# A change to a kernel

A Trainium2 kernel in raw Bass. Each change is traced through the code before it is run; then its result is given, and at the end why.

## The inputs

From the reference program:

~~~python
kernel_name = 'mk_decoder_preln_d1_seqx_r4_ae3bd0'
~~~

The reference program's inputs, by name, type and shape:

~~~text
x: float32 [8, 256, 256]
ctx_1024: float32 [8, 77, 256]
mask_BxSxS2_bk1: bool [8, 256, 77]
L0_attn_W_q: float32 [256, 256]
L0_attn_W_k: float32 [256, 256]
L0_attn_W_v: float32 [256, 256]
L0_attn_W_o: float32 [256, 256]
L0_xattn_W_Q: float32 [256, 1024]
L0_xattn_W_K: float32 [256, 1024]
L0_xattn_W_V: float32 [256, 1024]
L0_xattn_W_O: float32 [1024, 256]
L0_ffn_W_fc: float32 [1024, 256]
L0_ffn_b_fc: float32 [1024]
L0_ffn_A_fc: float32 [16, 256]
L0_ffn_B_fc: float32 [1024, 16]
L0_ffn_W_proj: float32 [256, 1024]
L0_ffn_b_proj: float32 [256]
L0_ffn_A_proj: float32 [16, 1024]
L0_ffn_B_proj: float32 [256, 16]
~~~

## The kernel

This version passes the check below. Parts that the changes do not touch are left out, as marked.

~~~python
from contextlib import ExitStack
import numpy as np
import concourse.bass as bass
from concourse import mybir
P = 128
F32 = mybir.dt.float32
F32R = mybir.dt.float32r
BF16 = mybir.dt.bfloat16
U8 = mybir.dt.uint8
ALU = mybir.AluOpType
ACT = mybir.ActivationFunctionType
AX_X = mybir.AxisListType.X
# ... lines 13 to 18 left out
def decoder_layer(nc, x, ctxT, mask, wqT, wkT, wvT, woT, wQ, wK, wV, wO, wfcT, bfc, Afc, BfcT,
                  wpjT, bpj, Apj, BpjT, cos, sin, out):
    NB, T, D = x.shape
    QT = T // P
    KD = D // P
    H = 16
    DH = D // H
    HH = H // 2
    HI = DH // 2
# ... lines 28 to 36 left out
    STK = 3 * DH
    SX = STK + 2
    SCALE = float(DH) ** -0.5
    XSCALE = float(DX) ** -0.5
    with ExitStack() as ctx:
        def sb(name, shape, dt=F32):
            return ctx.enter_context(nc.sbuf_tensor(name, shape, dt))
        def sem(name):
            return ctx.enter_context(nc.semaphore(name))
        bank = ctx.enter_context(nc.psum_tensor("banks", [P, 8, 512], F32))
# ... lines 47 to 70 left out
        xaT = pair("xaT", [P, KD, T])
        rot = sb("rot", [P, 2, 2, T])
        rot_s = pair("rot_s", [P, 2, 2, T])
# ... lines 74 to 77 left out
        q_stack = sb("q_stack", [P, HH, T], F32R)
        k_stack = sb("k_stack", [P, HH, T], F32R)
# ... lines 80 to 103 left out
        c2 = pair("c2", [P, 2, T])
        LOAD = KD * XD
        work = sb("work", [P, max(2 * LOAD, 4 * T + 16 * S2 + 3 * QT * D)])
        o = 4 * T
        p2T = work[0:S2, 0:o].rearrange("p (h t) -> p h t", t=T)
        gl = work[:, 0:o].rearrange("p (r a t) -> p r a t", r=2, t=T)
# ... lines 110 to 114 left out
        NS = NB * S2
# ... lines 116 to 126 left out
        VR = len(v_stage)
        wmax = sb("wmax", [P, 2])
# ... lines 129 to 134 stand in the diff
        raw_ld = [sem(f"raw{r}_ld") for r in range(2)] + [sem(f"raw{r}_reld") for r in range(2)]
        w_hi, w_lo = sem("w_hi"), sem("w_lo")
        kx_ps, kx_hi, kx_lo, kx_st = sem("kx_ps"), sem("kx_hi"), sem("kx_lo"), sem("kx_st")
        vx_ps, vx_ok, vx_st = sem("vx_ps"), sem("vx_ok"), [sem(f"vx_st{r}") for r in range(VR)]
        lora_up_ld, lora_down_ld, lora_ps = sem("lora_up_ld"), sem("lora_down_ld"), sem("lora_ps")
        wmax_ok, wmax_all, wstep = sem("wmax_ok"), sem("wmax_all"), sem("wstep")
        waited_sp, waited_dve, waited_pool = sem("waited_sp"), sem("waited_dve"), sem("waited_pool")
        x_ld, xres_ld = sem("x_ld"), sem("xres_ld")
        lna_st, lna_mv, lna_rs, xn_a_ok = sem("lna_st"), sem("lna_mv"), sem("lna_rs"), sem("xn_a_ok")
# ... lines 144 to 150 stand in the diff
        u_ok, ut_ps, rca_ok, att_ok = sem("u_ok"), sem("ut_ps"), sem("rca_ok"), sem("att_ok")
        atT_ps, att_hi, att_lo = sem("atT_ps"), sem("att_hi"), sem("att_lo")
        lna_ve, lnb_ve = sem("lna_ve"), sem("lnb_ve")
        o_ps, x1_ok = sem("o_ps"), sem("x1_ok")
        lnb_st, lnb_mv, lnb_rs, xn_b_ok = sem("lnb_st"), sem("lnb_mv"), sem("lnb_rs"), sem("xn_b_ok")
        xbT_ps, xbT_hi, xbT_lo = sem("xbT_ps"), sem("xbT_hi"), sem("xbT_lo")
        mask_ld, mask_ok, k2_ld, v2_ld = sem("mask_ld"), sem("mask_ok"), sem("k2_ld"), sem("v2_ld")
        q2_ps, q2_hi, q2_lo = sem("q2_ps"), sem("q2_hi"), sem("q2_lo")
        s2_ps, mx2_ok, sub_ok, e2_ok = sem("s2_ps"), sem("mx2_ok"), sem("sub_ok"), sem("e2_ok")
        sm2_ok, rc2_ok, nrm_ok = sem("sm2_ok"), sem("rc2_ok"), sem("nrm_ok")
        t2_ps, p2T_ok, c2_ps, c2_hi, c2_lo = (sem(n) for n in ("t2_ps", "p2T_ok", "c2_ps", "c2_hi", "c2_lo"))
        o2_ps, x2_ok, x2b_ok = sem("o2_ps"), sem("x2_ok"), sem("x2b_ok")
        fc_ps, gl_ok, hid_hi, hid_lo = sem("fc_ps"), sem("gl_ok"), sem("hid_hi"), sem("hid_lo")
        y_ps, y_ok, y_st = sem("y_ps"), sem("y_ok"), sem("y_st")
        def shifted_banks(a, g):
            ring = (0,) if isinstance(a, int) and a == 0 else (0, 5)
            return len(ring), ring[g % len(ring)]
        def elements(first, step):
            def run(eng):
# ... lines 170 to 173 left out
                    step(i, i - 1, i + 1, i + 2)
                step(NB - 2, NB - 3, NB - 1, None)
# ... lines 176 to 182 stand in the diff
                    [v.rearrange("p k n -> p (k n)") for v in wk2],
                    [v[:, 0:KD * NS] for v in k2]] + [
# ... lines 185 to 190 left out
        def load_raw(eng, k, *views):
            if k >= 2:
                eng.wait_ge(w_lo, k - 1)
# ... lines 194 to 197 left out
        def rows(w):
            return w.rearrange("(k p) n -> p k n", p=P)
        @block.sync
        def _(sp):
            sp.dma_start(x_in[:], x[0].rearrange("(q p) d -> p q d", p=P)).then_inc(x_ld, 16)
            load_raw(sp, QKV_W, *[(tiles(QKV_W, 3 * D)[:, :, j * D:(j + 1) * D], rows(w))
                              for j, w in enumerate((wqT, wkT, wvT))])
            load_raw(sp, WK_W, (tiles(WK_W, XD), rows(wK)))
            sp.dma_start(cos_t[:], cos).then_inc(const_ld, 16)
            sp.dma_start(sin_t[:], sin).then_inc(const_ld, 16)
            sp.dma_start(bfc_t[:], bfc).then_inc(const_ld, 16)
            sp.dma_start(bpj_t[:], bpj.broadcast_to([P, D])).then_inc(const_ld, 16)
            def load_x(n):
# ... lines 211 to 231 stand in the diff
                    sp.wait_ge(k2_zero, 1)
                sp.wait_ge(mask_ok, b)
                sp.sem_inc(waited_sp, 1)
                sp.dma_start(mask_u8[:], mask[b].rearrange("(q p) s -> p q s", p=P)).then_inc(mask_ld, 16)
                sp.wait_ge(s2_ps, 4 * b)
                sp.sem_inc(waited_sp, 1)
                for piece in range(2):
                    for p in range(2):
                        dst = k2[piece][64 * p:64 * p + DX, 0:XM * PAIR].bitcast(F32)
                        sp.dma_start(
                            dst.rearrange("p (m a s) -> p m a s", a=2, s=S2)[:, :, p, :],
                            k2_dram[piece, 64 * p:64 * p + DX].rearrange("p m (b s) -> p m b s", s=S2)[:, :, b, :]
                        ).then_inc(k2_ld, 16)
            def context_values(b):
                if isinstance(b, int) and b == 0:
                    for r in range(VR):
                        sp.wait_ge(vx_st[r], V_STORES[r])
                    sp.wait_ge(lora_ps, 2)
                sp.wait_ge(c2_ps, 4 * b)
                sp.sem_inc(waited_sp, 1)
# ... lines 252 to 259 stand in the diff
                    sp.dma_start(x_res[:], x[a].rearrange("(q p) d -> p q d", p=P)).then_inc(xres_ld, 16)
# ... lines 261 to 274 stand in the diff
            pool.memset(ident[:], 0.0)
            pool.memset(causal_qk[:], 0.0).then_inc(const_ok, 1)
# ... lines 277 to 286 left out
            pool.memset(v_aug[:, :, :, DH:DH + 1], 1.0).then_inc(const_ok, 1)
            pool.memset(k_stack[:].bitcast(F32), 1.0).then_inc(const_ok, 1)
# ... lines 289 to 292 left out
            def start_b():
                def store_keys(c):
                    m, count = K_GROUPS[c]
                    pool.wait_ge(kx_lo, 2 * (m + count))
                    for piece in range(2):
                        pool.dma_start(k2_dram[piece, :, m:m + count, :],
                                       k_stage[c][piece][:, 0:count].bitcast(F32)).then_inc(kx_st, 16)
# ... lines 300 to 303 left out
                load_raw(pool, WO_W, (tiles(WO_W, D), rows(woT)))
                pool.dma_start(x2[0:R, 0, :], Afc).then_inc(lora_up_ld, 16)
                pool.dma_start(lora_b, BfcT).then_inc(lora_up_ld, 16)
                load_raw(pool, WO2_W, (tiles(WO2_W, D), rows(wO)))
                load_raw(pool, FC_W, (tiles(FC_W, F), rows(wfcT)))
# ... lines 309 to 321 left out
                pool.dma_start(v2[0:R, :], Apj).then_inc(lora_down_ld, 16)
                load_raw(pool, WQ_W, (tiles(WQ_W, XD), rows(wQ)))
# ... lines 324 to 335 stand in the diff
                pool.wait_ge(ve_ok, n + 1)
                pool.tensor_tensor(rs[:], rs[:], half_a[:], ALU.pow).then_inc(rs_ok, 1)
# ... lines 338 to 342 left out
            def causal(a, g):
                pool.wait_ge(p_ok, HH * a + g + 1)
                pool.sem_inc(waited_pool, 1)
# ... lines 346 to 356 left out
                last.then_inc(x2b_ok, 1)
            def first():
                inverse_deviation(rs_a, lna_ve, lna_rs, 0)
                load_raw(pool, CTX_W, (tiles(CTX_W, NS), rows(ctxT)))
                load_raw(pool, WV_W, (tiles(WV_W, XD), rows(wV)))
# ... lines 362 to 374 stand in the diff
                    causal(a, 0)
                    causal(a, 1)
# ... lines 377 to 381 left out
                if M:
                    inverse_deviation(rs_a, lna_ve, lna_rs, m)
                if A:
                    for g in range(4, HH):
                        causal(a, g)
                if B:
# ... lines 388 to 396 stand in the diff
                    pool.wait_ge(y_ok, b + 1)
                    pool.dma_start(out[b].rearrange("(q p) d -> p q d", p=P), y).then_inc(y_st, 16)
# ... lines 399 to 401 left out
        def _(pe):
# ... lines 403 to 408 left out
            def keys(m):
                if m == 0:
                    pe.wait_ge(w_lo, CTX_W + 1)
                for half in range(2):
# ... lines 413 to 415 left out
                    for k in range(KD):
                        mm = product(bank[:, 3 + n % 4, 0:HS], both(wk2, slice(None), k, slice(m * P, m * P + P)),
# ... lines 418 to 420 left out
            def values2(t):
                if t == 0:
                    pe.wait_ge(w_lo, WV_W + 1)
                    pe.wait_ge(kx_lo, 2 * XM)
                rows = min(P, NS - t * P)
                for half in range(2):
# ... lines 427 to 429 left out
                    for k in range(KD):
                        mm = product(bank[0:rows, 3 + n % 4, :], both(ctx_s, slice(None), k, slice(t * P, t * P + rows)),
# ... lines 432 to 434 left out
            def lora_up():
                pe.wait_ge(vx_ok, 2 * VT)
                pe.wait_ge(lora_up_ld, 16 * 2)
                for k in range(KD):
                    for half in range(2):
                        mm = pe.matmul(bank[:, 3 + 2 * k + half, :], x2[0:R, 0, k * P:(k + 1) * P],
                                       lora_b[:, half * 512:(half + 1) * 512], start=True, stop=True)
                mm.then_inc(lora_ps, 1)
            def lora_down():
                pe.wait_ge(lora_down_ld, 16 * 2)
                pe.wait_ge(wstep, 6)
                for m in range(FM):
                    mm = pe.matmul(bank[:, 3 + m // 2, (m % 2) * D:(m % 2 + 1) * D], v2[0:R, m * P:(m + 1) * P],
                                   x2[0:R, 1, :], start=True, stop=True)
# ... lines 449 to 466 stand in the diff
                                     both(wqkv, slice(None), k, slice(w * D + j * P, w * D + (j + 1) * P)),
                                     both(xaT, slice(None), k), k == 0, k == KD - 1)
                mm.then_inc(qk_ps, 1)
            def project_v(a):
                pe.wait_ge(trig, 2 * a + 1)
                for q in range(QT):
                    for k in range(KD):
# ... lines 474 to 483 stand in the diff
                    pe.wait_ge(v_ok, a + 1)
                    pe.wait_ge(s_max, H * a + 1)
                else:
                    pe.wait_ge(s_max, H * a + 2 * g - 1)
                banks = ((2 * g) % 3, (2 * g + 1) % 3)
                for bk in banks:
                    pe.matmul(bank[:, bk, P:3 * P], ident_bf[:], causal_qk[:].rearrange("p a n -> p (a n)"),
                              start=True, stop=False, skip_group_check=True)
                for q in (1, 0):
                    for p in range(2):
                        rows = slice(64 * p, 64 * p + STK)
                        keys_q = (q + 1) * P
                        mm = pe.matmul(halves(banks[p])[:, 1 - q, 0:keys_q], q_stack[rows, g, q * P:(q + 1) * P],
                                       k_stack[rows, g, 0:keys_q], start=False, stop=(q == 0), skip_group_check=True)
                mm.then_inc(s_ps, 1)
            def transpose_max(a):
                pe.wait_ge(m_split, 3 * a + 3)
                for q in range(QT):
                    mm = pe.transpose(bank[0:32, 0, q * P:(q + 1) * P],
                                      mneg_s[:, 1 - q].rearrange("p a c h -> p (a c h)").bitcast(F32), ident[:])
                mm.then_inc(mT_ps, 1)
            def shifted(a, g):
                if g == 0:
                    pe.wait_ge(shift_ld, 16 * 2 * (a + 1))
                ring, bk = shifted_banks(a, g)
                if g >= ring:
                    pe.wait_ge(p_ok, HH * a + g + 1 - ring)
                for k in (1, 0):
                    for p in range(2):
                        rows = slice(64 * p, 64 * p + SX)
                        mm = pe.matmul(halves(bk + p)[:, 1 - k, k * P:T], k_stack[rows, g, k * P:(k + 1) * P],
                                       q_stack[rows, g, k * P:T], start=(k == 1), stop=(k == 0), skip_group_check=True)
                mm.then_inc(st_ps, 1)
            def weigh(a, g):
                pe.wait_ge(causal_ok, HH * a + 2 * g + 2)
                if g == 0:
                    pe.wait_ge(v_ok, a + 1)
                if g == 2:
                    pe.wait_ge(u_ok, 2 * a + 1)
# ... lines 523 to 529 left out
                mm.then_inc(pv_ps, 1)
            def turn_a(a):
                pe.wait_ge(u_ok, 2 * a + 2)
# ... lines 533 to 535 left out
                mm.then_inc(ut_ps, 1)
            def turn_back_a(a):
                pe.wait_ge(att_ok, a + 1)
# ... lines 539 to 551 left out
            def transpose_b(b, n):
                pe.wait_ge(xn_b_ok, 2 * b + n + 1)
                for k in range(KD):
                    for q in range(QT):
                        mm = pe.transpose(bank[:, 7 * n, k * T + q * P:k * T + (q + 1) * P],
                                          xn_b[:, q, k * P:(k + 1) * P], ident[:])
                mm.then_inc(xbT_ps, 1)
            def queries(b, g):
                if g == 0:
                    pe.wait_ge(xbT_hi, 2 * b + 1)
                    pe.wait_ge(xbT_lo, 2 * b + 1)
                    pe.wait_ge(gl_ok, 4 * b)
                for c in range(2):
                    m = 2 * g + c
                    for k in range(KD):
                        mm = product(halves(3 + g)[:, c, :], both(wq2, slice(None), k, slice(m * P, (m + 1) * P)),
                                     both(xbT, slice(None), k), k == 0, k == KD - 1)
                mm.then_inc(q2_ps, 1)
# ... lines 570 to 621 left out
            def hidden(b, g):
                if g == 0:
                    pe.wait_ge(xbT_hi, 2 * b + 2)
                    pe.wait_ge(xbT_lo, 2 * b + 2)
                    pe.wait_ge(c2_lo, 4 * b + 4)
                for c in range(2):
                    m = 2 * g + c
                    for k in range(KD):
                        mm = product(halves(3 + g)[:, c, :], both(wfc, slice(None), k, slice(m * P, (m + 1) * P)),
                                     both(xbT, slice(None), k), k == 0, k == KD - 1)
                mm.then_inc(fc_ps, 1)
            def project_down(b, g):
                pe.wait_ge(hid_lo, 4 * b + g + 1)
                for c in range(2):
                    m = 2 * g + c
                    for q in range(QT):
                        mm = product(halves(7)[:, q, :], both(hid, slice(None), m, slice(q * P, (q + 1) * P)),
                                     both(wpj, slice(None), m), m == 0 and q == 0, m == FM - 1,
                                     skip_group_check=True)
                if g == 3:
                    mm.then_inc(y_ps, 1)
            def first():
                pe.wait_ge(const_ok, 7)
                transpose_a(0)
                pe.wait_ge(w_lo, QKV_W + 1)
# ... lines 647 to 655 stand in the diff
                    queries(b, 3)
                if A and not B:
# ... lines 658 to 707 stand in the diff
                if A:
# ... lines 709 to 716 stand in the diff
                    output2(b, 3)
# ... lines 718 to 725 stand in the diff
                    transpose_b(b, 1)
                if A:
# ... lines 728 to 733 left out
                if B:
                    hidden(b, 0)
# ... lines 736 to 738 left out
                    weigh(a, 3)
                if B:
# ... lines 741 to 769 stand in the diff
            def split_hi(k):
                act.wait_ge(raw_sem[k], raw_count[k])
                if k == WQ_W:
                    act.wait_ge(vx_ps, 2 * VT)
                if k == WO2_W:
                    act.wait_ge(kx_st, 16 * 2 * len(K_GROUPS))
                if k == FC_W:
                    act.wait_ge(wstep, 6)
                if k == PJ_W:
                    act.wait_ge(wstep, 12)
                act.activation(split_to[k][0], raw_of[k], ACT.Copy).then_inc(w_hi, 1)
            def keys(m):
                for half in range(2):
                    n = 2 * m + half
                    act.wait_ge(kx_ps, n + 1)
                    act.activation(k_stage[m // KG][0][:, m % KG, half * HS:(half + 1) * HS], bank[:, 3 + n % 4, 0:HS],
                                   ACT.Copy).then_inc(kx_hi, 1)
# ... lines 787 to 793 stand in the diff
                    n = 2 * t + half
                    act.wait_ge(vx_ps, n + 1)
                    act.activation(v_stage[t % VR][0:rows, half * 512:(half + 1) * 512], bank[0:rows, 3 + n % 4, :],
                                   ACT.Copy).then_inc(vx_ok, 1)
            def copy(dst, src, done):
                act.activation(dst, src, ACT.Copy).then_inc(done, 1)
# ... lines 800 to 823 stand in the diff
                else:
                    act.wait_ge(pv_ps, 4 * a + g // 2 - 1)
                bk = shifted_banks(a, g)[1]
# ... lines 827 to 836 stand in the diff
            def attention_hi(a):
                act.wait_ge(atT_ps, a + 1)
                copy(attn_s[0].rearrange("p k t -> p (k t)"), bank[:, 0, :], att_hi)
            def xbT_part(b, n):
                act.wait_ge(xbT_ps, 2 * b + n + 1)
                act.wait_ge(fc_ps if n == 0 else q2_ps, 4 * b + 4 * n)
                copy(xbT[0][:].rearrange("p k t -> p (k t)"), bank[:, 7 * n, :], xbT_hi)
            def queries(b, g):
                act.wait_ge(q2_ps, 4 * b + g + 1)
                if g == 0:
                    act.wait_ge(y_ps, b)
                copy(q2[0][:, 2 * g:2 * g + 2], halves(3 + g), q2_hi)
# ... lines 849 to 851 left out
            def probabilities2(b, g):
# ... lines 853 to 857 left out
                copy(p2T.rearrange("p (c a) t -> p c (a t)", c=2), bank[0:S2, 5:7, :], p2T_ok)
            def context_hi(b, g):
                act.wait_ge(c2_ps, 4 * b + g + 1)
                act.wait_ge(o2_ps, 4 * b + g)
                copy(c2[0][:], halves(5), c2_hi)
            def hidden(b, g):
                act.wait_ge(fc_ps, 4 * b + g + 1)
                if g == 0:
                    act.wait_ge(c2_ps, 4 * b + 4)
                    act.wait_ge(s2_ps, 4 * b + 4)
                if g >= 2:
                    act.wait_ge(hid_lo, 4 * b + g - 1)
                for c in range(2):
                    m = 2 * g + c
                    last = act.activation(gl[:, g % 2, c, :], halves(3 + g)[:, c, :], ACT.Gelu,
                                          bias=bfc_t[:, m:m + 1])
                last.then_inc(gl_ok, 1)
                act.wait_ge(gl_ok, 4 * b + g + 1)
                copy(hid[0][:, 2 * g:2 * g + 2], gl[:, g % 2], hid_hi)
            def first():
# ... lines 878 to 893 stand in the diff
                    probabilities2(b, 0)
# ... lines 895 to 901 left out
                if A and not B:
                    for pr in range(XM // 2):
                        keys(pr)
                    split_hi(WV_W)
                    split_hi(WO_W)
# ... lines 907 to 912 left out
                if A:
# ... lines 914 to 961 stand in the diff
            def split_lo(k):
                dve.wait_ge(w_hi, k + 1)
                dve.tensor_tensor(split_to[k][1], raw_of[k], split_to[k][0].bitcast(F32),
                                  ALU.subtract).then_inc(w_lo, 1)
# ... lines 966 to 989 left out
            def keys(m):
                for half in range(2):
# ... lines 992 to 994 left out
                    dve.tensor_tensor(lo, bank[:, 3 + n % 4, 0:HS], hi.bitcast(F32), ALU.subtract).then_inc(kx_lo, 1)
            def statistics(src, st, mv, rs, sems, ve_ok, n):
# ... lines 997 to 1001 left out
                dve.sem_inc(waited_dve, 1)
# ... lines 1003 to 1014 left out
            def low(dst, src, hi, done):
                dve.tensor_tensor(dst, src, hi.bitcast(F32), ALU.subtract).then_inc(done, 1)
# ... lines 1017 to 1021 left out
            def norm_a(a):
                dve.wait_ge(xaT_ps, a)
# ... lines 1024 to 1036 stand in the diff
                    last = dve.tensor_tensor(dst, halves(2 - w),
                                             table[:].rearrange("p t -> p () t").broadcast_to([P, 2, T]), ALU.mult)
                last.then_inc(trig, 1)
            def maxima(a, h):
                if h % 2 == 0:
                    dve.wait_ge(s_ps, HH * a + h // 2 + 1)
                if h == 0:
                    dve.wait_ge(m_split, 3 * a)
                dve.tensor_reduce(mneg[:, :, h % 2, h // 2], bank[:, h % 3, 0:3 * P].rearrange("p (c n) -> p c n", n=P),
                                  AX_X, ALU.max, negate=True).then_inc(s_max, 1)
            def split_max(a):
                dve.wait_ge(s_max, H * a + H)
# ... lines 1049 to 1053 left out
                low(mneg_s[:, :, :, 1, :], mneg[:, 1:3], mneg_s[:, :, :, 0, :], m_split)
            def attention(a):
                dve.wait_ge(ut_ps, a + 1)
                u = bank[:, 0:QT, :].rearrange("p q (h e) -> p q h e", h=H)
                dve.reciprocal(rc_a[:], u[:, :, :, DH]).then_inc(rca_ok, 1)
                dve.wait_ge(rca_ok, a + 1)
                for q in range(QT):
                    last = dve.tensor_tensor(attn[:, q, :].rearrange("p (h d) -> p h d", h=H), u[:, q, :, 0:DH],
                                             rc_a[:, q].rearrange("p h -> p h ()").broadcast_to([P, H, DH]), ALU.mult)
                last.then_inc(att_ok, 1)
# ... lines 1064 to 1085 left out
            def xbT_part(b, n):
                dve.wait_ge(xbT_hi, 2 * b + n + 1)
                low(xbT[1][:].rearrange("p k t -> p (k t)"), bank[:, 7 * n, :],
                    xbT[0][:].rearrange("p k t -> p (k t)"), xbT_lo)
            def queries(b, g):
                dve.wait_ge(q2_hi, 4 * b + g + 1)
                low(q2[1][:, 2 * g:2 * g + 2], halves(3 + g), q2[0][:, 2 * g:2 * g + 2], q2_lo)
# ... lines 1093 to 1111 left out
            def context_lo(b, g):
                dve.wait_ge(c2_hi, 4 * b + g + 1)
                low(c2[1][:], halves(5), c2[0][:], c2_lo)
# ... lines 1115 to 1118 left out
            def hidden_lo(b, g):
                dve.wait_ge(hid_hi, 4 * b + g + 1)
                low(hid[1][:, 2 * g:2 * g + 2], gl[:, g % 2], hid[0][:, 2 * g:2 * g + 2], hid_lo)
# ... lines 1122 to 1126 left out
            def first():
                statistics_a(0)
                norm_a(0)
                xaT_part(0)
                split_lo(QKV_W)
# ... lines 1132 to 1143 stand in the diff
                    softmax2(b, 0)
                if A and not B:
                    for pr in range(XM // 2):
                        keys(pr)
                    split_lo(WV_W)
                    split_lo(WO_W)
# ... lines 1150 to 1155 left out
                if B:
                    sums2(b, 0)
                    queries(b, 3)
# ... lines 1159 to 1200 left out
                if A:
                    maxima(a, 15)
# ... lines 1203 to 1210 stand in the diff
                    norm_b(b, 1)
                    xbT_part(b, 1)
                if A and not B:
                    add_lora(0, FC_W)
                    split_lo(WO2_W)
                    split_lo(FC_W)
                if M:
                    statistics_a(m)
                    norm_a(m)
                if A and not B:
                    split_lo(WQ_W)
                    largest(1, PJ_W)
                    scale(1, PJ_W)
# ... lines 1224 to 1251 stand in the diff
IN_ORDER = ["x", "ctxT", "mask", "wqT", "wkT", "wvT", "woT", "wQ", "wK", "wV", "wO", "wfcT", "bfc", "Afc", "BfcT",
            "wpjT", "bpj", "Apj", "BpjT", "cos", "sin"]
def rotary_tables(tokens, head_width, repeat):
# ... lines 1255 to 1261 stand in the diff
           L0_ffn_W_proj, L0_ffn_b_proj, L0_ffn_A_proj, L0_ffn_B_proj):
    import concourse.bacc as bacc
    from concourse.bass_utils import run_bass_kernel_spmd
    H = 16
    nb, tokens, d = x.shape
# ... lines 1267 to 1274 stand in the diff
        "mask": np.asarray(mask_BxSxS2_bk1),
        "wqT": rotary_order(L0_attn_W_q), "wkT": rotary_order(L0_attn_W_k),
        "wvT": np.asarray(L0_attn_W_v).T, "woT": np.asarray(L0_attn_W_o).T,
        "wQ": L0_xattn_W_Q, "wK": L0_xattn_W_K, "wV": L0_xattn_W_V, "wO": L0_xattn_W_O,
        "wfcT": np.asarray(L0_ffn_W_fc).T, "bfc": np.asarray(L0_ffn_b_fc).reshape(f // P, P).T,
        "Afc": L0_ffn_A_fc, "BfcT": np.asarray(L0_ffn_B_fc).T,
        "wpjT": np.asarray(L0_ffn_W_proj).T, "bpj": np.asarray(L0_ffn_b_proj).reshape(1, d),
        "Apj": L0_ffn_A_proj, "BpjT": np.asarray(L0_ffn_B_proj).T, "cos": cos, "sin": sin,
# ... lines 1283 to 1285 left out
    for name in IN_ORDER:
        a = np.ascontiguousarray(laid[name])
        arrays[f"in_{name}"] = a
        args.append(nc.dram_tensor(f"in_{name}", a.shape, mybir.dt.from_np(a.dtype), kind="ExternalInput").ap())
    out = nc.dram_tensor("out_y", x.shape, F32, kind="ExternalOutput").ap()
# ... lines 1291 to 1293 left out
~~~

## The check

Each version is built for the chip and then run in the instruction-level simulator with its race detector on. The run must end, and the outputs must be finite and agree with the reference within bounds. A version can fail by a data race, a semaphore race, a deadlock, NaN or inf, wrong values, a read of memory that it has not written, or a refusal by the build. The simulator fills memory that was never written with NaN and refuses most reads of bytes that still belong to an earlier tile. The race detector takes semaphore waits and drains, with what follows from them, as order. Queue order serves between TensorE's matmuls and transposes, except in the row-tile case below; on another engine it does not order a compute instruction's write after an earlier compute instruction's read, whatever the distance. It also counts as data races, when nothing orders them, two engines on one PSUM bank and 32-partition quadrant, reads included; two matmuls from different row tiles of one tiling mode into one bank and quadrant; and two Pool instructions in which different Q7 cores both read or both write the same 16 partitions, the cores being counted from each operand's start partition. A wait on an engine's compute instruction covers its earlier compute instructions. Most reads of SBUF or PSUM bytes last written under another tensor's name are refused, padding included.

## Change 1, to the kernel above

~~~diff
--- before.py
+++ after.py
@@ -129,6 +129,7 @@
         wscale = sb("wscale", [P, 2])
         winv = sb("winv", [P, 2])
         k2_dram = nc.dram_tensor("k2_dram", [2, P, XM, NS], F32, kind="Internal").ap()
+        rot_dram = nc.dram_tensor("rot_dram", [2, 2, 2, P, T], F32, kind="Internal").ap()
         v2_dram = nc.dram_tensor("v2_dram", [NS, XD], F32, kind="Internal").ap()
         block = ctx.enter_context(nc.Block())
         const_ld, const_ok, k2_zero = sem("const_ld"), sem("const_ok"), sem("k2_zero")
@@ -144,7 +145,7 @@
         xaT_ps, xaT_hi, xaT_lo = sem("xaT_ps"), sem("xaT_hi"), sem("xaT_lo")
         qk_ps, v_ps, v_ok = sem("qk_ps"), sem("v_ps"), sem("v_ok")
         trig, rot_ok, rot_hi, rot_lo = sem("trig"), sem("rot_ok"), sem("rot_hi"), sem("rot_lo")
-        stack_ld, shift_ld = sem("stack_ld"), sem("shift_ld")
+        rot_st, stack_ld, shift_ld = sem("rot_st"), sem("stack_ld"), sem("shift_ld")
         s_ps, s_max = sem("s_ps"), sem("s_max")
         m_split, mT_ps, mT_ok = sem("m_split"), sem("mT_ps"), sem("mT_ok")
         st_ps, p_ok, pv_ps, causal_ok = sem("st_ps"), sem("p_ok"), sem("pv_ps"), sem("causal_ok")
@@ -176,7 +177,7 @@
                 step(NB - 1, NB - 2, None, None)
                 step(None, NB - 1, None, None)
             return run
-        N_CONST = 5
+        STACK_DMAS = 8
         QKV_W, WK_W, CTX_W, WV_W, WO_W, WO2_W, FC_W, WQ_W, PJ_W = range(9)
         K_GROUPS = [(g, min(KG, XM - g)) for g in range(0, XM, KG)]
         split_to = [[v[:].rearrange("p k n -> p (k n)") for v in wqkv],
@@ -211,21 +212,27 @@
                 sp.wait_ge(xn_a_ok, n)
                 sp.sem_inc(waited_sp, 1)
                 sp.dma_start(x_in[:], x[n].rearrange("(q p) d -> p q d", p=P)).then_inc(x_ld, 16)
-            def stacks(n):
-                for w, (stack, order) in enumerate(((q_stack, (0, 0, 1)), (k_stack, (0, 1, 0)))):
-                    if w == 0:
-                        sp.wait_ge(st_ps, HH * n)
+            def store_rotated(n):
+                sp.wait_ge(stack_ld, 16 * STACK_DMAS * n)
+                sp.sem_inc(waited_sp, 1)
+                for w in range(2):
                     for piece, done in ((0, rot_hi), (1, rot_lo)):
                         sp.wait_ge(done, 2 * n + w + 1)
-                        for c in range(3):
-                            if order[c] != piece:
-                                continue
-                            for p in range(2):
-                                for j in range(2):
-                                    row = 64 * p + c * DH + j * HI
-                                    sp.dma_start(stack[row:row + HI, :, :].bitcast(F32),
-                                                 rot_s[piece][64 * p:64 * p + 64, w, j, :].bitcast(F32)
-                                                 ).then_inc(stack_ld, 16)
+                        sp.sem_inc(waited_sp, 1)
+                        sp.dma_start(rot_dram[w, piece].rearrange("j x t -> x j t"),
+                                     rot_s[piece][:, w].bitcast(F32)).then_inc(rot_st, 16)
+            def stacks(n):
+                sp.wait_ge(rot_st, 16 * 4 * (n + 1))
+                sp.sem_inc(waited_sp, 1)
+                sp.wait_ge(st_ps, HH * n)
+                sp.sem_inc(waited_sp, 1)
+                for w, (stack, pieces, one) in enumerate(((q_stack, 0, 2 * DH), (k_stack, DH, 0))):
+                    rows = rot_dram[w].rearrange("c j (i g p) t -> p (c j i) g t", g=HH, p=2)
+                    for p in range(2):
+                        at = 64 * p + pieces
+                        sp.dma_start(stack[at:at + 2 * DH, :, :].bitcast(F32), rows[p]).then_inc(stack_ld, 16)
+                        at = 64 * p + one
+                        sp.dma_start(stack[at:at + DH, :, :].bitcast(F32), rows[p, 0:DH]).then_inc(stack_ld, 16)
             def context(b):
                 if isinstance(b, int) and b == 0:
                     sp.wait_ge(kx_st, 16 * 2 * len(K_GROUPS))
@@ -252,8 +259,12 @@
                 sp.dma_start(v2, v2_dram.rearrange("(b s) n -> b s n", s=S2)[b]).then_inc(v2_ld, 16)
             def first():
                 load_x(1)
+                store_rotated(0)
                 stacks(0)
+                store_rotated(1)
             def step(a, b, n, m):
+                if n is not None and b is not None:
+                    store_rotated(n)
                 if a is not None:
                     sp.wait_ge(x1_ok, a)
                     sp.sem_inc(waited_sp, 1)
@@ -261,14 +272,14 @@
                     if m is not None:
                         load_x(m)
                     sp.wait_ge(mT_ok, a + 1)
+                    sp.sem_inc(waited_sp, 1)
                     for p in range(2):
                         sp.dma_start(q_stack[64 * p + STK:64 * p + SX, :, :].bitcast(F32),
                                      mnegT[p * H:(p + 1) * H, :].bitcast(F32)).then_inc(shift_ld, 16)
                     context(a)
+                    context_values(a)
                 if n is not None:
                     stacks(n)
-                if a is not None:
-                    context_values(a)
             elements(first, step)(sp)
         @block.gpsimd
         def _(pool):
@@ -324,12 +335,14 @@
                 load_raw(pool, PJ_W, (tiles(PJ_W, D), rows(wpjT)))
             def rotate(a, w):
                 pool.wait_ge(trig, 2 * a + w + 1)
-                if w == 0:
-                    pool.wait_ge(ut_ps, a)
+                if w == 0 and not (isinstance(a, int) and a < 2):
+                    pool.wait_ge(ut_ps, a - 1)
                 pool.tensor_tensor(rot[:, w, 0, :], tcos[:, 0, :], tsin[:, 1, :], ALU.subtract)
                 pool.tensor_tensor(rot[:, w, 1, :], tcos[:, 1, :], tsin[:, 0, :], ALU.add).then_inc(rot_ok, 1)
                 pool.wait_ge(rot_hi, 2 * a + w + 1)
                 pool.wait_ge(rot_ok, 2 * a + w + 1)
+                if w == 0 and not (isinstance(a, int) and a == 0):
+                    pool.wait_ge(rot_st, 16 * 4 * a)
                 pool.tensor_tensor(rot_s[1][:, w], rot[:, w], rot_s[0][:, w].bitcast(F32),
                                    ALU.subtract).then_inc(rot_lo, 1)
             def inverse_deviation(rs, ve_ok, rs_ok, n):
@@ -362,13 +375,17 @@
                 rotate(0, 0)
                 rotate(0, 1)
                 inverse_deviation(rs_a, lna_ve, lna_rs, 1)
+                rotate(1, 0)
+                rotate(1, 1)
                 start_b()
             def step(a, b, n, m):
                 A, B, N, M = (e is not None for e in (a, b, n, m))
+                if B and N:
+                    rotate(n, 0)
+                    rotate(n, 1)
                 if B:
                     normalise(b, 0)
                     normalise(b, 1)
-                if B:
                     normalise(b, 2)
                     normalise(b, 3)
                 if A:
@@ -388,9 +405,6 @@
                     residual_bias(b)
                 if A and not B:
                     quantiser(1)
-                if N:
-                    rotate(n, 0)
-                    rotate(n, 1)
                 if A:
                     inverse_deviation(rs_b, lnb_ve, lnb_rs, 2 * a)
                 if B:
@@ -449,18 +463,19 @@
                 mm.then_inc(lora_ps, 1)
             def transpose_a(a):
                 pe.wait_ge(xn_a_ok, a + 1)
+                if isinstance(a, int) and a == 1:
+                    pe.wait_ge(trig, 2)
                 for k in range(KD):
                     for q in range(QT):
-                        mm = pe.transpose(bank[:, 2, k * T + q * P:k * T + (q + 1) * P],
+                        mm = pe.transpose(bank[:, 1, k * T + q * P:k * T + (q + 1) * P],
                                           xn_a[:, q, k * P:(k + 1) * P], ident[:])
                 mm.then_inc(xaT_ps, 1)
             def project(a, w):
                 if w == 0:
                     pe.wait_ge(xaT_hi, a + 1)
                     pe.wait_ge(xaT_lo, a + 1)
-                    pe.wait_ge(u_ok, 2 * a)
-                else:
-                    pe.wait_ge(att_ok, a)
+                    if not (isinstance(a, int) and a == 0):
+                        pe.wait_ge(v_ok, a)
                 for j in range(2):
                     for k in range(KD):
                         mm = product(halves(2 - w)[:, j, :],
@@ -474,10 +489,10 @@
                         mm = product(halves(2)[:, q, :], both(xaT, slice(None), k, slice(q * P, (q + 1) * P)),
                                      both(wqkv, slice(None), k, slice(2 * D, 3 * D)), k == 0, k == KD - 1)
                 mm.then_inc(v_ps, 1)
-            def scores(a, g):
+            def scores(a, g, rotated):
                 if g == 0:
-                    pe.wait_ge(stack_ld, 16 * 24 * (a + 1))
-                    pe.wait_ge(trig, 2 * a + 2)
+                    pe.wait_ge(stack_ld, 16 * STACK_DMAS * (a + 1))
+                    pe.wait_ge(trig, 2 * rotated)
                     if not (isinstance(a, int) and a == 0):
                         pe.wait_ge(xbT_lo, 2 * a - 1)
                 elif g == 1:
@@ -647,9 +662,19 @@
                 project(0, 0)
                 project(0, 1)
                 project_v(0)
+                transpose_a(1)
+                project(1, 0)
+                project(1, 1)
             def step(a, b, n, m):
                 A, B, N, M = (e is not None for e in (a, b, n, m))
-                if B:
+                if A:
+                    rotated = n + 1 if N else a + 1
+                if B:
+                    if N:
+                        project(n, 0)
+                    transpose_b(b, 0)
+                    if N:
+                        project(n, 1)
                     for g in range(3):
                         queries(b, g)
                     scores2(b, 0)
@@ -658,50 +683,50 @@
                     for pr in range(XM):
                         keys(pr)
                 if A:
-                    scores(a, 0)
+                    scores(a, 0, rotated)
                 if B:
                     scores2(b, 1)
                 if A:
-                    scores(a, 1)
+                    scores(a, 1, rotated)
                 if A and not B:
                     values2(0)
                 if B:
                     transpose2(b, 0)
                 if A:
-                    scores(a, 2)
+                    scores(a, 2, rotated)
                 if A and not B:
                     values2(1)
                 if B:
                     weigh2(b, 0)
                     scores2(b, 2)
                 if A:
-                    scores(a, 3)
+                    scores(a, 3, rotated)
                 if A and not B:
                     values2(2)
                 if B:
                     transpose2(b, 1)
                     output2(b, 0)
                 if A:
-                    scores(a, 4)
+                    scores(a, 4, rotated)
                 if B:
                     weigh2(b, 1)
                     scores2(b, 3)
                 if A:
-                    scores(a, 5)
+                    scores(a, 5, rotated)
                 if A and not B:
                     values2(3)
                 if B:
                     transpose2(b, 2)
                     output2(b, 1)
                 if A:
-                    scores(a, 6)
+                    scores(a, 6, rotated)
                 if B:
                     weigh2(b, 2)
                 if A and not B:
                     for v in range(4, VT):
                         values2(v)
                 if A:
-                    scores(a, 7)
+                    scores(a, 7, rotated)
                 if B:
                     transpose2(b, 3)
                     output2(b, 2)
@@ -709,8 +734,6 @@
                     transpose_max(a)
                 if B:
                     weigh2(b, 3)
-                if N:
-                    transpose_a(n)
                 if A and not B:
                     lora_up()
                 if B:
@@ -718,8 +741,6 @@
                 if A:
                     for g in range(3):
                         shifted(a, g)
-                    if N:
-                        pe.wait_ge(xaT_lo, n + 1)
                     weigh(a, 0)
                     shifted(a, 3)
                 if B:
@@ -741,29 +762,23 @@
                     hidden(b, 1)
                 if A:
                     turn_a(a)
-                if N:
-                    project(n, 0)
+                if B:
+                    hidden(b, 2)
                 if A:
                     turn_back_a(a)
-                if N:
-                    project(n, 1)
-                if B:
-                    hidden(b, 2)
+                if B:
                     hidden(b, 3)
                 if A:
                     output_a(a)
                 if N:
                     project_v(n)
-                if B:
-                    project_down(b, 0)
-                    project_down(b, 1)
-                if A:
-                    if not B:
-                        pe.wait_ge(w_lo, PJ_W + 1)
-                    transpose_b(a, 0)
-                if B:
-                    project_down(b, 2)
-                    project_down(b, 3)
+                if M:
+                    transpose_a(m)
+                if B:
+                    for g in range(4):
+                        project_down(b, g)
+                if A and not B:
+                    pe.wait_ge(w_lo, PJ_W + 1)
             elements(first, step)(pe)
         @block.scalar
         def _(act):
@@ -787,7 +802,7 @@
             def values2(t):
                 rows = min(P, NS - t * P)
                 if t == 1:
-                    act.wait_ge(rot_lo, 2)
+                    act.wait_ge(rot_lo, 4)
                 if t >= VR:
                     act.wait_ge(vx_st[t % VR], 16 * (t // VR))
                 for half in range(2):
@@ -800,24 +815,26 @@
             def xaT_part(a):
                 act.wait_ge(xaT_ps, a + 1)
                 act.wait_ge(v_ps, a)
-                copy(xaT[0][:].rearrange("p k t -> p (k t)"), bank[:, 2, :], xaT_hi)
+                copy(xaT[0][:].rearrange("p k t -> p (k t)"), bank[:, 1, :], xaT_hi)
             def values(a):
                 act.wait_ge(v_ps, a + 1)
                 act.wait_ge(pv_ps, 4 * a)
                 copy(v_aug[:, :, :, 0:DH], halves(2).rearrange("p q (h d) -> p q h d", h=H), v_ok)
             def rotated(a, w):
                 act.wait_ge(rot_ok, 2 * a + w + 1)
+                if w == 0 and not (isinstance(a, int) and a == 0):
+                    act.wait_ge(rot_st, 16 * 4 * a)
                 copy(rot_s[0][:, w], rot[:, w], rot_hi)
             def maxima(a):
                 act.wait_ge(mT_ps, a + 1)
                 act.wait_ge(shift_ld, 32 * a)
                 copy(mnegT[:], bank[0:32, 0, 0:T], mT_ok)
-            def exponentials(a, g):
+            def exponentials(a, g, rotated):
                 act.wait_ge(st_ps, HH * a + g + 1)
                 if g < 4:
                     if g == 0:
                         act.wait_ge(pv_ps, 4 * a)
-                        act.wait_ge(rot_ok, 2 * a + 2)
+                        act.wait_ge(rot_ok, 2 * rotated)
                         if isinstance(a, int) and a == 0:
                             for r in range(2, VR):
                                 act.wait_ge(vx_st[r], V_STORES[r])
@@ -827,10 +844,10 @@
                 n = 2 * g % 8
                 act.activation(probs[:, n:n + 2, :], bank[:, bk:bk + 2, P:4 * P], ACT.Exp,
                                scale=SCALE).then_inc(p_ok, 1)
-            def unnormalised(a, c):
+            def unnormalised(a, c, rotated):
                 act.wait_ge(pv_ps, 4 * a + 2 * c + 2)
                 if c == 0:
-                    act.wait_ge(rot_lo, 2 * a + 2)
+                    act.wait_ge(rot_lo, 2 * rotated)
                     if isinstance(a, int) and a == 0:
                         act.wait_ge(vx_st[1], V_STORES[1])
                 copy(unnorm[:, 2 * c:2 * c + 2], halves(2), u_ok)
@@ -878,16 +895,27 @@
                 xaT_part(0)
                 split_hi(QKV_W)
                 split_hi(WK_W)
-                split_hi(CTX_W)
                 rotated(0, 0)
                 rotated(0, 1)
                 values(0)
+                xaT_part(1)
+                split_hi(CTX_W)
+                rotated(1, 0)
+                rotated(1, 1)
                 act.wait_ge(const_ld, 16 * 4)
             def step(a, b, n, m):
                 A, B, N, M = (e is not None for e in (a, b, n, m))
-                if B:
-                    for g in range(3):
-                        queries(b, g)
+                if A:
+                    turned = n + 1 if N else a + 1
+                if B:
+                    xbT_part(b, 0)
+                    queries(b, 0)
+                    if N:
+                        rotated(n, 0)
+                    queries(b, 1)
+                    queries(b, 2)
+                    if N:
+                        rotated(n, 1)
                     exponentials2(b, 0)
                     queries(b, 3)
                     exponentials2(b, 1)
@@ -914,48 +942,41 @@
                     maxima(a)
                 if B:
                     context_hi(b, 3)
-                if N:
-                    xaT_part(n)
                 if A and not B:
                     split_hi(WO2_W)
                 if A:
                     for g in range(2):
-                        exponentials(a, g)
+                        exponentials(a, g, turned)
                 if A and not B:
                     split_hi(FC_W)
                 if A:
                     for g in range(2, 4):
-                        exponentials(a, g)
+                        exponentials(a, g, turned)
                 if A and not B:
                     split_hi(WQ_W)
                 if B:
                     xbT_part(b, 1)
                 if A:
                     for g in range(4, 6):
-                        exponentials(a, g)
-                    unnormalised(a, 0)
+                        exponentials(a, g, turned)
+                    unnormalised(a, 0, turned)
                     for g in range(6, 8):
-                        exponentials(a, g)
-                    unnormalised(a, 1)
+                        exponentials(a, g, turned)
+                    unnormalised(a, 1, turned)
                 if A and not B:
                     split_hi(PJ_W)
                 if B:
                     hidden(b, 0)
+                    hidden(b, 1)
                 if A:
                     attention_hi(a)
-                if N:
-                    rotated(n, 0)
-                if B:
-                    hidden(b, 1)
-                if N:
-                    rotated(n, 1)
                 if B:
                     hidden(b, 2)
                     hidden(b, 3)
                 if N:
                     values(n)
-                if A:
-                    xbT_part(a, 0)
+                if M:
+                    xaT_part(m)
             elements(first, step)(act)
         @block.vector
         def _(dve):
@@ -1024,13 +1045,17 @@
                 norm(x_in, xn_a, mv_a, rs_a, sems_a, a)
             def xaT_part(a):
                 dve.wait_ge(xaT_hi, a + 1)
-                low(xaT[1][:].rearrange("p k t -> p (k t)"), bank[:, 2, :],
+                low(xaT[1][:].rearrange("p k t -> p (k t)"), bank[:, 1, :],
                     xaT[0][:].rearrange("p k t -> p (k t)"), xaT_lo)
             def rotary(a, w):
                 dve.wait_ge(qk_ps, 2 * a + w + 1)
                 if w == 0:
-                    dve.wait_ge(pv_ps, 4 * a)
-                    dve.wait_ge(const_ld, 16 * 4)
+                    if isinstance(a, int) and a == 0:
+                        dve.wait_ge(const_ld, 16 * 4)
+                    else:
+                        dve.wait_ge(rot_ok, 2 * a)
+                    if not (isinstance(a, int) and a < 2):
+                        dve.wait_ge(pv_ps, 4 * (a - 1))
                 else:
                     dve.wait_ge(rot_ok, 2 * a + w)
                 for dst, table in ((tcos, cos_t), (tsin, sin_t)):
@@ -1132,12 +1157,20 @@
                 split_lo(WK_W)
                 rotary(0, 0)
                 rotary(0, 1)
-                split_lo(CTX_W)
                 statistics_a(1)
                 norm_a(1)
+                xaT_part(1)
+                split_lo(CTX_W)
+                rotary(1, 0)
+                rotary(1, 1)
             def step(a, b, n, m):
                 A, B, N, M = (e is not None for e in (a, b, n, m))
                 if B:
+                    if N:
+                        rotary(n, 0)
+                    xbT_part(b, 0)
+                    if N:
+                        rotary(n, 1)
                     mask_bias(b)
                     for g in range(3):
                         queries(b, g)
@@ -1203,8 +1236,6 @@
                     split_max(a)
                 if B:
                     context_lo(b, 3)
-                if N:
-                    xaT_part(n)
                 if B:
                     residual_b(b)
                     statistics_b(b, 1)
@@ -1224,28 +1255,26 @@
                     for part in range(3):
                         quantise(1, PJ_W, part)
                     add_lora(1, PJ_W)
+                if B:
+                    hidden_lo(b, 0)
                 if A:
                     attention(a)
-                if N:
-                    rotary(n, 0)
+                if B:
+                    hidden_lo(b, 1)
                 if A:
                     attention_lo(a)
+                if B:
+                    hidden_lo(b, 2)
                 if A and not B:
                     split_lo(PJ_W)
-                if N:
-                    rotary(n, 1)
-                if B:
-                    hidden_lo(b, 0)
-                    hidden_lo(b, 1)
                 if A:
                     residual_a(a)
                     statistics_b(a, 0)
                     norm_b(a, 0)
                 if B:
-                    hidden_lo(b, 2)
                     hidden_lo(b, 3)
-                if A:
-                    xbT_part(a, 0)
+                if M:
+                    xaT_part(m)
                 if B:
                     result(b)
             elements(first, step)(dve)
@@ -1255,7 +1284,7 @@
     half = head_width // 2
     theta = np.float32(10000.0) ** (np.float32(-2.0) * np.arange(half, dtype=np.float32) / np.float32(head_width))
     angles = np.arange(tokens, dtype=np.float32)[None, :] * theta.astype(np.float32)[:, None]
-    rows = [np.tile(np.repeat(f(angles).astype(np.float32), repeat, axis=0), (2, 1)) for f in (np.cos, np.sin)]
+    rows = [np.repeat(f(angles).astype(np.float32), repeat, axis=0) for f in (np.cos, np.sin)]
     return rows
 def kernel(x, ctx_1024, mask_BxSxS2_bk1, L0_attn_W_q, L0_attn_W_k, L0_attn_W_v, L0_attn_W_o, L0_xattn_W_Q,
            L0_xattn_W_K, L0_xattn_W_V, L0_xattn_W_O, L0_ffn_W_fc, L0_ffn_b_fc, L0_ffn_A_fc, L0_ffn_B_fc,
@@ -1267,8 +1296,8 @@
     hw = d // H
     def rotary_order(w):
         w = np.asarray(w).reshape(H // 2, 2, hw // 2, 2, d)
-        return w.transpose(4, 3, 1, 2, 0).reshape(d, d)
-    cos, sin = rotary_tables(tokens, hw, H // 2)
+        return w.transpose(4, 3, 2, 0, 1).reshape(d, d)
+    cos, sin = rotary_tables(tokens, hw, H)
     f = L0_ffn_W_fc.shape[0]
     laid = {
         "x": x, "ctxT": np.asarray(ctx_1024).transpose(2, 0, 1).reshape(d, -1),
~~~

### Trace

1. Hunks in order.
   - Adds DRAM `rot_dram` and semaphore `rot_st`. `N_CONST` becomes `STACK_DMAS = 8`.
   - SP: `store_rotated` is new, `stacks` reads back from DRAM, and `context_values(a)` moves ahead of `stacks(n)`.
   - Pool: `rotate` moves one element earlier, waits `ut_ps, a - 1`, and gains a `rot_st` wait.
   - PE: `transpose_a` goes to bank 1. `project` moves to `first` and the step start, with changed waits. `transpose_b(b, 0)` moves to the step start, and `scores` waits `trig, 2 * rotated`.
   - ACT: `values2` waits `rot_lo` 4, `xaT_part` reads bank 1, and the `rotated`, `xbT_part` and `hidden` calls move.
   - DVE: `rotary` waits change, and `xaT_part`, `rotary`, `hidden_lo` and `xbT_part` move.
   - Host: partition order of wq/wk and of the rotary tables.

2. Shapes. The banks imply T=256, D=256, KD=QT=2, H=16, DH=16, HI=8, HH=8, STK=48, SX=50. The weight transpose `(4, 3, 2, 0, 1)` gives columns (j, i, g, p), so partition x = 16i+2g+p. The tables repeat each of 8 angles 16 times, which is 128 rows indexed by i. The rearrange `"c j (i g p) t -> p (c j i) g t"` needs mergeable strides: i steps 16T, and 8·16T = 128T is j's step; 2·128T is c's. Row = 16c+8j+i, the former `c * DH + j * HI` plus i. The layout agrees.

3. Do the stacks still pair terms? q receives pieces at 0 (hi, lo) and hi at 32: [hi, lo, hi]. k receives hi at 0 and pieces at 16: [hi, hi, lo]. The products are hi·hi, lo·hi and hi·lo, the same three as before. Rows 48 and 49 stay untouched, so the k ones and q maxima survive. DMAs per element: 2·2·2 = 8, equal to `STACK_DMAS`. The sources are 32x8x256 and 16x8x256, matching the destinations.

4. DRAM order. Stores for n wait `stack_ld, 16 * STACK_DMAS * n`, that is 0, 128, 256, so the previous loads have landed. Loads wait `rot_st` 64, 128, and so on. The Trainium skill's DMA page says only the completion semaphore orders two DMAs; both directions have it. All of w, piece, j, x, t are written before a read.

5. Could `rot_st` be met by mixed increments? Pool waits 64a after `rot_hi`, when store(a) may already be adding to it. SP issued store(a) only after its own `sp.wait_ge(rot_st, 16 * 4 * (n + 1))` for n=a-1, so 64a was already reached. ACT also passed that value before raising `rot_hi`. The increments are cumulative and ordered.

6. `rot_s` overwrite. ACT writes `rot_s[0][:, w]` and Pool writes `rot_s[1]` after `rot_st` 64a at w=0. That covers all four stores of a-1, w=1 included.

7. `rot` overwrite at a=1, where no `ut_ps` wait runs. Pool's `rotate(0,0)` third op reads `rot[:,0]`, and `rotate(1,0)` writes it. Queue order does not serve there. Pool waited `rot_ok` 2 in `rotate(0,1)`, an increment from an op later than that read, so the read is covered. For w=1, `rotate(1,0)` waits `rot_ok` 3 and `rot_st` 64, which cover the reader behind `rot_lo` 2. ACT's reads are covered by the `rot_hi` waits. At n=2, `ut_ps` 1 follows `unnormalised(0, 0)`, which waited `rot_lo` 4.

8. The waits suggest that tcos/tsin share space with `probs`, and `rot` with `unnorm`; the allocations are left out. With rotation one element ahead, `rotary(n)` waits `pv_ps, 4 * (a - 1)`: at n=2 it is 4, all of element 0's weighing. `exponentials(0,0)` waits `rot_ok` 4 and `exponentials(1,0)` waits 6. `values2(1)` waits `rot_lo` 4, covering both prologue rotations. In the last A step N is None, so `rotated = a + 1`, which asks for increments that exist.

9. PSUM in the prologue. `transpose_a(0)` writes bank 1. `project(0,0)` writes bank 2 and `project(0,1)` bank 1 after `xaT_lo` 1. `project_v(0)` writes bank 2 after `trig` 1. `transpose_a(1)` writes bank 1 after `trig` 2. `project(1,0)` writes bank 2 after `xaT_lo` 2 and `v_ok` 1. `project(1,1)` writes bank 1, whose readers finished at `xaT_lo` 2. Closed.

10. PSUM in step(1,0,2,3). `project(2,0)` has `v_ok` 2, covering the bank 2 reads of `values(1)`. `transpose_b(0,0)` in bank 0 waits `xn_b_ok` 1. `scores(1,0)` on banks 0 and 1 waits `trig` 6 and `xbT_lo` 1. `scores(1,1)` on bank 2 waits `v_ok` 2. The removed `xaT_lo` wait before `weigh` guarded bank 2, which no longer holds a transpose at that point; `transpose_max` has waited `m_split`, behind the maxima.

11. Step end: `project_v(n)` takes bank 2 after `turn_a` waited `u_ok`. `transpose_a(m)` takes bank 1 after `turn_back_a` waited `att_ok`, so the u reads are over. The bank of `output_a` is left out. If it were bank 1, `residual_a` could overlap; the printed lines do not show that.

12. Buffers: `xaT_part(m)` waits `v_ps, m`, so `project_v(m-1)` has read `xaT`. `norm_a(m)` waits `xaT_ps, m`, met at the previous step's end. `xbT_part(b,0)` waits `fc_ps` 4b, covering the previous hidden reads.

13. Deadlock in `first`. DVE `norm_a(1)` needs Pool's `inverse_deviation` 1, which follows `rotate(0,1)` and ACT's `rotated(0,1)`; both come earlier. `split_hi(CTX_W)` needs a load that Pool issues before rotating. ACT `rotated(1,0)` needs `rot_st` 64 from SP's `store_rotated(0)`, whose `rot_lo` 2 comes before. No cycle.

14. Deadlock in steady state. DVE `rotary(2,0)`, then Pool `rotate(2,0)` raises `rot_ok` 5, then ACT after `queries(b,0)` raises `rot_hi` 5. That query needs `xbT_lo`, from DVE before `rotary(2,1)`. `rotary(2,1)` needs only `qk_ps` 6 and `rot_ok` 5. In the tail, `hidden_lo(0)` precedes `attention`, and ACT `hidden(0)` and `hidden(1)` precede `attention_hi`. PE issues hidden 0 and 1 before `turn_a`, and ACT `hidden(2)` needs `hid_lo` 4b+1. SP's earlier `context_values(0)` needs `lora_ps` 2, and the printed waits of `lora_down` do not depend on `stacks(1)`. The sequence runs.

15. The last two steps have no N or M. `transpose_b(b,0)` and both `xbT_part(b,0)` still run under B, so element NB-1 finishes. `N_CONST` has no printed use; `const_ld` waits 16·4 for four DMAs.

16. No fault was found on the printed lines. The riskiest new access is Pool's overwrite of `rot` and `rot_s` at element 1, closed by the `rot_ok` waits and `pool.wait_ge(rot_st, 16 * 4 * a)`. The residual doubt is aliasing and `output_a`'s bank in unprinted lines, where a data race would be the likeliest failure. The forecast is a pass.

Verdict before the run: it passes the check (chance of passing: 75 in 100).

### Result

The version passed the check. It also gave the right result on a Trainium2 chip.

## Why change 1 passed

A near version deadlocked:

~~~text
DeadlockException: Deadlock detected!
simulate(): machine quiescent with 14 timeline(s) still parked — deadlock:
  Core 0: PL waits for DVE, DVE waits for PL.
  The program has branches, so an instruction said to be still to come may never run.
  Core 0: PL is stuck at I-385 (TensorTensor, kernel.py:350): lna_ve (Sem163) is 1 and must be >= 2. DVE I-4757 (TensorScalarPtr, kernel.py:1027) would add 1, but comes 7 instructions after I-4747, where DVE is stuck; 3 more instructions would add to it.
  Core 0: DVE is stuck at I-4747 (TensorTensor, kernel.py:1061): rot_ok (Sem141) is 
~~~

From that version to this one:

~~~diff
--- before.py
+++ after.py
@@ -373,8 +373,9 @@
                 load_raw(pool, CTX_W, (tiles(CTX_W, NS), rows(ctxT)))
                 load_raw(pool, WV_W, (tiles(WV_W, XD), rows(wV)))
+                rotate(0, 0)
+                rotate(0, 1)
                 inverse_deviation(rs_a, lna_ve, lna_rs, 1)
-                for n in range(2):
-                    rotate(n, 0)
-                    rotate(n, 1)
+                rotate(1, 0)
+                rotate(1, 1)
                 start_b()
             def step(a, b, n, m):
~~~

The change queues a second rotation in the prologue, so the place most easily broken is Pool's order there. DVE's `first` runs `rotary(0, 0)`, `rotary(0, 1)`, then `statistics_a(1)`. `rotary(0, 1)` stops at `dve.wait_ge(rot_ok, 2 * a + w)`, that is 1, which only Pool's `rotate(0, 0)` can supply. Pool's `inverse_deviation(rs_a, lna_ve, lna_rs, 1)` stops at `pool.wait_ge(ve_ok, n + 1)`, that is `lna_ve` 2, for which DVE must get past the rotations.

This version keeps `rotate(0, 0)` and `rotate(0, 1)` ahead of that call and puts only `rotate(1, 0)` and `rotate(1, 1)` behind it. The second pair needs element 1 normalised, hence the call's result.

The near version placed all four rotations after the call. Its message shows the cycle: Pool at `lna_ve` 1, needing 2; DVE at I-4747, a TensorTensor waiting on `rot_ok`, with the adding instruction I-4757 seven instructions later on DVE. The message breaks off before the `rot_ok` value; the waiting call is `rotary(0, 1)`, since `rotary(0, 0)` waits `const_ld` instead and the other `rotary` calls come after `statistics_a(1)`.

The rule comes from the code and the message: each engine issues its own queue in order, so a wait must not stand ahead of the work that lets its signaller proceed. This version also gave the right result on the chip.

The trace in hindsight. The forecast was right. Step 13 decided it: it placed Pool's `inverse_deviation` 1 after `rotate(0,1)` and ended with "No cycle", which is true of the printed order. It did not name the DVE half, `rotary(0,1)` waiting `rot_ok` 1 before `statistics_a(1)`, and step 16 ranked the overwrite of `rot` and `rot_s` as riskiest instead. Step 8 rested on a guess about what tcos, tsin and `rot` share, and step 11 on left-out lines for the bank of `output_a`; the checker's pass shows no race from either in the simulator, and the chip's result was right too.

To carry over. When a prologue takes on another element's work, pair every wait in each engine's queue with its signaller, and check that the signaller is not itself held by work queued behind that wait, as `lna_ve` and `rot_ok` were here.
